# Rebalancing set-up and residual work across engines: row clearing, mask copies, low-part splits, and y store and reload in four pieces

A Trainium2 kernel in raw Bass, reviewed for correctness before it was run.

## The reference

~~~python
import numpy as np
import jax
import jax.numpy as jnp
def _softmax(x, axis=-1):
    return jax.nn.softmax(x, axis=axis)
def _gelu(x):
    return jax.nn.gelu(x, approximate=True)
def _silu(x):
    return jax.nn.silu(x)
def _sigmoid(x):
    return jax.nn.sigmoid(x)
def _layernorm(x, axis=-1, eps=1e-05):
    m = jnp.mean(x, axis=axis, keepdims=True)
    v = jnp.var(x, axis=axis, keepdims=True)
    return (x - m) / jnp.sqrt(v + eps)
def _scatter_add(tgt, idx, src, axis=0):
    return tgt.at[idx].add(src)
def _segment_sum(src, seg, n):
    return jax.ops.segment_sum(src, seg, n)
kernel_name = 'mk_seq_postln_d1_jaxref_r4_e8e808'
def setup_inputs(seed: int=0):
    np.random.seed(seed)
    _w = jnp.asarray
    def _L0_attn_setup():
        import jax, jax.numpy as jnp
        import numpy as np
        N_EMBD = 256
        N_HEAD = 16
        HEAD_SIZE = 64
        LN_EPS = 0.001
        key = jax.random.key(seed)
        ks = jax.random.split(key, 7)
        B, S, D, H, E = (4, 512, N_EMBD, N_HEAD, HEAD_SIZE)
        x = jax.random.normal(ks[0], (B, S, D), dtype=jnp.float32)
        scale = 1.0 / np.sqrt(D)
        Wq = jax.random.normal(ks[1], (H, D, E), dtype=jnp.float32) * scale
        Wk = jax.random.normal(ks[2], (H, D, E), dtype=jnp.float32) * scale
        Wv = jax.random.normal(ks[3], (H, D, E), dtype=jnp.float32) * scale
        Wo = jax.random.normal(ks[4], (H * E, D), dtype=jnp.float32) * scale
        gamma = jnp.ones((D,), dtype=jnp.float32)
        beta = jnp.zeros((D,), dtype=jnp.float32)
        return {'x': x, 'Wq': Wq, 'Wk': Wk, 'Wv': Wv, 'Wo': Wo, 'gamma': gamma, 'beta': beta}
    _L0_attn_in = _L0_attn_setup()
    def _L0_ffn_setup():
        import jax, jax.numpy as jnp
        import numpy as np
        DIM = 256
        HIDDEN = 768
        SCALE = 1.0 / 127.0
        def _dequant(w_int, dtype):
            return w_int.astype(dtype) * jnp.asarray(SCALE, dtype)
        key = jax.random.key(seed)
        k_x, k_g, k_u, k_d = jax.random.split(key, 4)
        x = jax.random.normal(k_x, (4, 512, DIM), dtype=jnp.float32)
        w_gate = jax.random.randint(k_g, (HIDDEN, DIM), -127, 128, dtype=jnp.int32)
        w_up = jax.random.randint(k_u, (HIDDEN, DIM), -127, 128, dtype=jnp.int32)
        w_down = jax.random.randint(k_d, (DIM, HIDDEN), -127, 128, dtype=jnp.int32)
        return {'x': x, 'w_gate': w_gate, 'w_up': w_up, 'w_down': w_down}
    _L0_ffn_in = _L0_ffn_setup()
    _d = {'L0_attn_x': _L0_attn_in['x'], 'L0_attn_Wq': _L0_attn_in['Wq'], 'L0_attn_Wk': _L0_attn_in['Wk'], 'L0_attn_Wv': _L0_attn_in['Wv'], 'L0_attn_Wo': _L0_attn_in['Wo'], 'L0_attn_gamma': _L0_attn_in['gamma'], 'L0_attn_beta': _L0_attn_in['beta'], 'L0_ffn_w_gate': _L0_ffn_in['w_gate'], 'L0_ffn_w_up': _L0_ffn_in['w_up'], 'L0_ffn_w_down': _L0_ffn_in['w_down']}
    _x0 = _d['L0_attn_x']
    _d['L0_attn_x'] = jax.random.normal(jax.random.fold_in(jax.random.key(seed), 1), (4, 1024, 256), dtype=_x0.dtype)
    del _x0
    return _d
def reference(L0_attn_x, L0_attn_Wq, L0_attn_Wk, L0_attn_Wv, L0_attn_Wo, L0_attn_gamma, L0_attn_beta, L0_ffn_w_gate, L0_ffn_w_up, L0_ffn_w_down):
    def _L0_attn_ref(x, Wq, Wk, Wv, Wo, gamma, beta):
        import jax, jax.numpy as jnp
        import numpy as np
        N_EMBD = 256
        N_HEAD = 16
        HEAD_SIZE = 64
        LN_EPS = 0.001
        B, S, D = x.shape
        H, _, E = Wq.shape
        q = jnp.einsum('bsd,hde->bhse', x, Wq)
        k = jnp.einsum('bsd,hde->bhse', x, Wk)
        v = jnp.einsum('bsd,hde->bhse', x, Wv)
        scores = jnp.einsum('bhse,bhte->bhst', q, k)
        causal = jnp.tril(jnp.ones((S, S), dtype=bool))
        scores = jnp.where(causal, scores / jnp.sqrt(jnp.float32(E)), jnp.float32(-jnp.inf))
        attn = jax.nn.softmax(scores, axis=-1)
        out = jnp.einsum('bhst,bhte->bhse', attn, v)
        heads = out.transpose(0, 2, 1, 3).reshape(B, S, H * E)
        y = x + heads @ Wo
        mu = jnp.mean(y, axis=-1, keepdims=True)
        var = jnp.mean(jnp.square(y - mu), axis=-1, keepdims=True)
        y = (y - mu) * jax.lax.rsqrt(var + LN_EPS) * gamma + beta
        return y
    def _L0_ffn_ref(x, w_gate, w_up, w_down):
        import jax, jax.numpy as jnp
        import numpy as np
        DIM = 256
        HIDDEN = 768
        SCALE = 1.0 / 127.0
        def _dequant(w_int, dtype):
            return w_int.astype(dtype) * jnp.asarray(SCALE, dtype)
        wg = _dequant(w_gate, x.dtype)
        wu = _dequant(w_up, x.dtype)
        wd = _dequant(w_down, x.dtype)
        gate = jnp.einsum('bsd,hd->bsh', x, wg)
        up = jnp.einsum('bsd,hd->bsh', x, wu)
        h = jax.nn.silu(gate) * up
        return jnp.einsum('bsh,dh->bsd', h, wd)
    x = L0_attn_x
    x = _layernorm(x + _L0_attn_ref(x, L0_attn_Wq, L0_attn_Wk, L0_attn_Wv, L0_attn_Wo, L0_attn_gamma, L0_attn_beta), axis=-1)
    x = _layernorm(x + _L0_ffn_ref(x, L0_ffn_w_gate, L0_ffn_w_up, L0_ffn_w_down), axis=-1)
    return x
_drawn_inputs = setup_inputs
def setup_inputs(seed=0):
    import zlib
    import numpy as np
    out = dict(_drawn_inputs(seed))
    spreads = {'L0_attn_gamma': (1.0, 0.2), 'L0_attn_beta': (0.0, 0.1)}
    factors = {}
    for name, (base, spread) in spreads.items():
        noise = np.random.default_rng([zlib.crc32(name.encode()), seed]).standard_normal(out[name].shape)
        drawn = base * np.exp(spread * noise) if base else spread * noise
        out[name] = jnp.asarray(drawn.astype(out[name].dtype))
    for name, factor in factors.items():
        out[name] = (out[name] * factor).astype(out[name].dtype)
    return out
~~~

## The kernel before

This version passed the check below.

Parts that the change does not touch are left out, as marked.

~~~python
import concourse.bass as bass
from concourse import mybir
from collections import namedtuple
from contextlib import ExitStack
F32 = mybir.dt.float32
F32R = mybir.dt.float32r
BF16 = mybir.dt.bfloat16
I32 = mybir.dt.int32
ALU = mybir.AluOpType
ACT = mybir.ActivationFunctionType
AX = mybir.AxisListType
P = 128
B, S, D = 4, 1024, 256
H, E = 16, 64
HID = 768
KD = D // P
QH = 4
NQ = H // QH
NIT = B * NQ
TT = S // P
CH = 512
LN_EPS_ATTN = 1e-3
LN_EPS = 1e-5
SCALE = float(E) ** -0.5
WSCALE = 1.0 / 127.0
MASKED = -1e30
LOWEST = -3e38
PIECES = [
# ... lines 29 to 34 left out
DIAG = {0: (0,), 2: (0, 3), 5: (0, 2), 7: (0,), 8: (0, 3)}
NS = len(PIECES)
NST = QH * NS
NG = NIT * NST
NH = NIT * QH
C0_DONE, C1_DONE = 6, 9
V_TILES = [(0, 1), (3, 6), (2, 4), (5, 7)]
V_LAST, V_FIRST = [4, 6, 8, 9], {0: 1, 2: 2, 5: 3, 8: 4}
MAXB = [
# ... lines 44 to 52 left out
PAIRED = 2
MDIAG = {0: (0, 3), 2: (1, 3), 3: (0, 3), 4: (3,), 6: (3,)}
MAX_LEAD = 13
T_LEAD = 3
LAG, RING = 2, 3
# ... lines 58 to 60 left out
    return NS + (NS + 1) * h + (1 if h < NH - 1 else 0)
P1_AT, P1_AT_FIRST = [-1, 1, 2, 3], [-5, -4, -3, -2]
WO_AT, WO_AT_LAST, WO_AT_END = [11, 13, 15, 21], [11, 13, 15, 16], [9, 10, 11, 12]
P0_AT = [17, 18, 19, 20]
V_AT, V_AT_FIRST = [32, 34, NST + 4, NST + 6], [24, 26, 28, 30]
LOAD_RAW_AT, RAW_HI_AT, RAW_LO_AT = [3, 4, 9, 10], [7, 8, 10, 12], [8, 9, 11, 13]
FFN_LOAD_AT, FFN_CONV_AT = [3 + 3 * j for j in range(9)], [5 + 3 * j for j in range(9)]
NORM_AT = [(20, 23), (18, 22)]
TAIL_LAG = NQ + 1
XTRA = NIT - TAIL_LAG
def tail_at(load, ln1, tr, up, down, store):
    return dict(LOAD=load, XB=ln1, LN1=ln1, LN1R=ln1 + 1, N1=ln1 + 2, GAM=ln1 + 3, ADD=ln1 + 4, LN2=ln1 + 5,
                LN2R=ln1 + 6, X2=ln1 + 7, TR=tr, X1=tr + 1, UP=up, GLU=[a + 1 for a in up], HL=[a + 2 for a in up],
                DOWN=down, Y2=[a + 1 for a in down], LN3=down[2] + 1, LN3R=down[2] + 2, OUT=down[2] + 3, STORE=store)
STEADY = tail_at(-5, -1, 7, [9, 23, 29], [12, 26, 32], 36)
LAST_A = tail_at(-5, -1, 7, [9, 18, 22], [12, 21, 25], 29)
LAST_B = tail_at(6, 10, 26, [28, 32, 36], [31, 35, 39], 43)
Tail = namedtuple("Tail", "xt x1h x1l th hh hl bk")
Stat = namedtuple("Stat", "st mv rs nb")
def build(nc, xT, x, wqkv, wo, wg, wu, wd, gamma, beta, out, yscr, rscr, wscr):
    ctx = ExitStack()
    with ctx:
        def sb(name, shape, dt=F32):
            return ctx.enter_context(nc.sbuf_tensor(name, shape, dt))
        def sem(name):
            return ctx.enter_context(nc.semaphore(name))
        WC = 3 * QH * E
        WH = WC // 2
# ... lines 89 to 93 left out
        VW = 3 * E
        VH, VL = sb("VH", [P, TT, 2, VW], F32R), sb("VL", [P, TT, 2, VW], F32R)
        pe_ = sb("probs", [P, 2, CH])
        ph, pl = sb("probs_hi", [P, RING, CH], F32R), sb("probs_lo", [P, RING, CH], F32R)
        HT = sb("heads_T", [P, 3, S])
# ... lines 99 to 119 left out
        bank = [ctx.enter_context(nc.psum_tensor(f"bank{i}", [P, CH], F32)) for i in range(8)]
# ... lines 121 to 133 left out
        T = [tail_set(0, [x_tail[:, :, :], x1h, x1l, th, hh, hl], misc)]
# ... lines 135 to 139 left out
        EXTRA = NQ
# ... lines 141 to 148 left out
        x_loaded, w_loaded0 = [sem(f"x_loaded{j}") for j in range(4)], [sem(f"w_loaded_first{j}") for j in range(4)]
        raw_loaded = [sem("raw_loaded0"), sem("raw_loaded1")]
        w_stored, w_loaded = sem("w_stored"), sem("w_loaded")
        q_dup, k_dup = [sem("q_dup0"), sem("q_dup1")], [sem("k_dup0"), sem("k_dup1")]
        max_row = [sem(f"max_row{n}") for n in range(QH)]
        sums_loaded, recip_stored, recip_bc = sem("sums_loaded"), sem("recip_stored"), sem("recip_bc_loaded")
        wo_loaded, y_stored, y_inited = sem("wo_loaded"), sem("y_stored"), sem("y_inited")
        tail_loaded = [sem(f"tail_loaded{g}") for g in range(NQ + 1)]
        out_stored, consts_loaded = sem("out_stored"), sem("consts_loaded")
        const_step, const_b, buf_init = sem("const_step"), sem("const_bf16"), sem("rows_initialised")
        v_init = sem("v_constants")
        pro_xhi, pro_xlo, pro_whi, pro_wlo = sem("prologue_x_hi"), sem("prologue_x_lo"), sem("prologue_w_hi"), sem("prologue_w_lo")
        raw_hi, raw_free = sem("raw_hi_done"), sem("raw_free")
        proj_mm, proj_hi, proj_lo = sem("proj_mm"), sem("proj_hi"), sem("proj_lo")
        v_mm, v_hi, v_lo = sem("v_mm"), sem("v_hi"), sem("v_lo")
        mx_mm, mx_read, mx_comb = sem("max_scores"), sem("max_read"), sem("max_combined")
# ... lines 165 to 171 left out
        DV = numbered(["st1a", "st1b", "mv1a", "mv1b", "st2a", "st2b", "mv2a", "mv2b", "x1lo"]
                      + [f"{k}{r}" for r in range(3) for k in ("tg", "hh", "h", "y2")] + ["st3a", "st3b", "mv3a", "mv3b"])
        PL = numbered(["xb", "e1", "r1", "m1", "s1", "gam", "add", "e2", "r2", "m2", "s2", "hl0", "hl1", "hl2",
                       "e3", "r3", "m3", "s3"])
        AC = numbered(["n1a", "n1b", "n2a", "n2b", "x1hi", "tanh0", "tanh1", "tanh2", "n3a", "n3b"])
        PEC = numbered(["tr", "g0", "u0", "d0", "g1", "u1", "d1", "g2", "u2", "d2"])
        ND, NP, NA, NPE = len(DV), len(PL), len(AC), len(PEC)
        def proj_unit(it, pair, u):
            return 8 * it + 4 * pair + u
        def raw_job(it, p):
            if it < NQ:
                return 4 * it + p
            return 4 * NQ + p if it == NQ else 4 * NQ + 9 + 4 * (it // NQ - 1) + p
        def hi_before(it):
            return 4 * it if it < NQ else 4 * NQ + 4 * (it // NQ - 1)
        def v_due(g, u):
# ... lines 188 to 196 left out
        def wo_due(g, u):
            it, s = divmod(g, NST)
            at = WO_AT_END if it == NIT else WO_AT_LAST if it == NIT - 1 else WO_AT
            return it - 1 if it >= 1 and s == at[u] else None
        def wo_bank(wi, u):
            return misc[(u + 1) % 2] if wi == NIT - 1 else misc[(1, 1, 0, 1)[u]]
        def has_pieces(it):
            return 0 <= it < NIT - 1 and (it < NQ or it % NQ == NQ - 1)
        def running(n):
            return NQ < n < NIT
        def tails(g):
            for n in range(XTRA + 1):
                it, gset, at = (NIT - 1, EXTRA, LAST_B) if n == XTRA else (n + TAIL_LAG, 0, LAST_A if n == XTRA - 1 else STEADY)
                if at["LOAD"] <= g - NST * it <= at["STORE"]:
                    yield (0 if gset else n), gset, g - NST * it, at
        def first_w(p):
            return y[:, :, :].rearrange("p t d -> p (t d)")[:, WH * p:WH * p + WH]
        def finals(g):
            return XTRA if g == 0 else 0
        FIRST, END = -19, NG + 14
        block = ctx.enter_context(nc.Block())
        @block.sync
        def _(sp):
            def bits(ap):
                return ap.bitcast(F32)
            def x_piece(b, p):
                return xT[b:b + 1, p % KD, :, CH * (p // KD):CH * (p // KD) + CH].rearrange("o p n -> (o p) n")
            def w_piece(quad, p):
                return wqkv[quad:quad + 1, p % KD, :, WH * (p // KD):WH * (p // KD) + WH].rearrange("o p n -> (o p) n")
            def raw_piece(it, p):
                nxt, j = it + 1, raw_job(it, p)
                if j > 1:
                    sp.wait_ge(raw_free, j - 1)
                if it < NQ - 1:
                    sp.dma_start(raw[:, j % 2, 0:WH], w_piece(nxt, p)).then_inc(raw_loaded[j % 2], 16)
                else:
                    sp.dma_start(raw[:, j % 2, :], x_piece(nxt // NQ, p)).then_inc(raw_loaded[j % 2], 16)
            def ffn_piece(p):
                j = raw_job(NQ, p)
                sp.wait_ge(raw_free, j - 1)
                src = (wg, wu, wd)[p // 3].rearrange("p a b -> p (a b)")[:, CH * (p % 3):CH * (p % 3) + CH]
                sp.dma_start(raw[:, j % 2, :].bitcast(I32), src).then_inc(raw_loaded[j % 2], 16)
            def store_w(quad):
                for n, W in enumerate((wh, wl)):
# ... lines 241 to 253 left out
            def dup_k(it, pair):
                a, b = 2 * pair, 2 * pair + 1
                sp.wait_ge(proj_hi, 2 * proj_unit(it, pair, 3) + 2)
                sp.dma_start(bits(K2[0:E, a, :]), bits(K1[0:E, a, :])).then_inc(k_dup[pair], 16)
                sp.dma_start(bits(K2[E:P, b, :]), bits(K1[E:P, b, :])).then_inc(k_dup[pair], 16)
            def max_to_row(h):
                n = h % QH
                sp.wait_ge(mx_read, mx_event_t(h) + 1)
                if h < QH:
                    sp.wait_ge(buf_init, 2 * (h // 2) + 1)
                row = E if n % 2 == 0 else 0
                sp.dma_start(bits(Q2[row:row + 1, n, :]).rearrange("o (j q) -> o j q", j=TT), bits(M8[:, h % 2, :])).then_inc(max_row[n], 16)
            def sums(h):
                sp.wait_ge(ht_copied, 2 * h + 2)
                if h:
                    sp.wait_ge(recip_done, h)
                src = HT[E:E + 1, h // 2 % 3, :] if h % 2 == 0 else rsum[0:1, :]
                sp.dma_start(S64[:, :], src.rearrange("o (a b) -> o a b", a=E)).then_inc(sums_loaded, 16)
            def recip_store(h):
                n = h % QH
# ... lines 274 to 281 left out
                sp.dma_start(RB[rows, :], rscr[n:n + 1, :].partition_broadcast(E).rearrange("e o n -> e (o n)")).then_inc(recip_bc, 16)
            def load_wo(it):
                if it:
                    sp.wait_ge(wo_mm, 4 * it)
                q = it % NQ
                sp.dma_start(WoS[:, :, :], wo[q:q + 1, :, :, :].rearrange("o r p d -> p (o r) d")).then_inc(wo_loaded, 16)
            def y_store(b):
                sp.wait_ge(y_added, 16 * b)
                if b > 1:
                    sp.wait_ge(tail_loaded[0], 32 * NQ * (b - 1))
                sp.dma_start(yscr.rearrange("(t p) d -> p t d", p=P), y[:, :, :]).then_inc(y_stored, 16)
            def y_init(b):
                if b:
                    sp.wait_ge(y_stored, 16 * b)
                sp.dma_start(y[:, :, :], x[b:b + 1, :, :].rearrange("o (t p) d -> p (o t) d", p=P)).then_inc(y_inited, 16)
            def x_load(tt, g):
                j = tt % NQ
                src = x[tt // NQ:tt // NQ + 1, 2 * P * j:2 * P * j + 2 * P, :].rearrange("o (t p) d -> p (o t) d", p=P)
                sp.dma_start(T[g].xt, src).then_inc(tail_loaded[g], 16)
            def tail_load(tt, g):
                if g == 0 and tt > 1:
                    sp.wait_ge(out_stored, 16 * (tt - 1))
                if g == 0 and tt:
                    sp.wait_ge(tpool[0], NP * (tt - 1) + PL["add"])
                if g == EXTRA:
                    sp.wait_ge(out_stored, 16 * (XTRA - 1))
                    sp.wait_ge(tpool[0], NP * (XTRA - 1) + PL["add"])
                j = tt % NQ
                sp.dma_start(rows_of(tt, g), yscr[2 * P * j:2 * P * j + 2 * P, :].rearrange("(t p) d -> p t d", p=P)).then_inc(tail_loaded[g], 16)
                x_load(tt, g)
            def tail_store(tt, n, g, final=False):
# ... lines 313 to 316 left out
            def step(g):
                it, s = divmod(g, NST)
                nxt = it + 1
                live = 0 <= it < NIT
                for n, gset, ts, at in tails(g):
                    if ts == at["STORE"]:
                        tail_store(XTRA if gset else n, n, gset)
                    if ts == at["LOAD"]:
                        tail_load(XTRA if gset else n, gset)
                if s == 2 and live:
                    dup_q(it, 1)
                if s == 3 and it >= 1:
                    sums(QH * it - 1)
                if has_pieces(it) and s in LOAD_RAW_AT:
                    raw_piece(it, LOAD_RAW_AT.index(s))
# ... lines 332 to 351 left out
                if s == 18 and 0 <= it < NQ - 1:
                    sp.wait_ge(raw_free, raw_job(it, 3) + 1)
                    store_w(nxt)
                if s == 19 and nxt < NIT:
                    dup_q(nxt, 0)
                if s == 21 and live:
                    sums(QH * it + 1)
                if s == 22 and nxt < NIT:
                    dup_k(nxt, 0)
                if s == 23 and live:
                    recip_store(QH * it + 1)
                    load_wo(it)
                    if it == 0:
                        y_init(0)
                    elif it % NQ == 0:
                        y_store(it // NQ)
                if s == 24 and live:
                    recip_load(QH * it + 1)
                if s == 25 and live:
                    max_to_row(QH * it + 3)
                if s == 28 and live and it and it % NQ == 0:
                    y_init(it // NQ)
                if s == 30 and live:
                    sums(QH * it + 2)
                if s == 32 and live:
                    recip_store(QH * it + 2)
                if s == 34 and nxt < NIT:
                    max_to_row(QH * nxt)
                if s == 35 and live:
                    recip_load(QH * it + 2)
                if g == NG - 10:
                    sp.wait_ge(tpool[EXTRA], PL["add"])
                    x_load(NIT - NQ, 0)
                    sp.wait_ge(wo_mm, 4 * (NIT - 1))
                    x_load(NIT - NQ + 1, 1)
                    x_load(NIT - NQ + 2, 2)
                    sp.wait_ge(raw_free, raw_job(NIT - 1 - NQ, 3) + 1)
                    x_load(NIT - NQ + 3, 3)
            for p in range(4):
                if p % 2 == 0:
                    for q in (p, p + 1):
                        sp.dma_start(HT[:, q % KD, CH * (q // KD):CH * (q // KD) + CH], x_piece(0, q)).then_inc(x_loaded[q], 16)
                    for q in (p, p + 1):
                        sp.dma_start(first_w(q), w_piece(0, q)).then_inc(w_loaded0[q], 16)
# ... lines 396 to 405 left out
        def _(pe):
            mm, tr = nc.tensor.matmul, nc.tensor.transpose
            def inputs_ready(it, u):
                if it == 0:
                    return
                if it <= NQ or it % NQ == 0:
                    pe.wait_ge(raw_free, raw_job(it - 1, 3 if u else 1) + 1)
                if it >= NQ:
                    pe.wait_ge(w_loaded, 32 * (it - NQ + 1))
# ... lines 415 to 464 left out
            def wo_unit(wi, u):
# ... lines 466 to 476 left out
                elif u == 1:
                    pe.wait_ge(y_added, 4 * wi + 1)
                elif u == 2:
                    if running(it):
# ... lines 481 to 483 left out
                elif it == NIT - 1:
                    pe.wait_ge(y_added, 4 * wi + 2)
                else:
                    pe.wait_ge(proj_lo, 2 * proj_unit(it + 1, 0, 2) + 2)
                if u == 0:
                    pe.wait_ge(wo_loaded, 16 * (wi + 1))
                if u % 2 == 0:
                    pe.wait_ge(ht_norm, 4 * wi + 3 + u // 2)
                bk = wo_bank(wi, u)
                for t in range(2):
                    tok = P * (2 * u + t)
                    for r in range(2):
                        last = mm(bk[:, D * t:D * t + D], HT[:, (2 * wi + r) % 3, tok:tok + P], WoS[:, r, :],
                                  start=(r == 0), stop=(r == 1))
                last.then_inc(wo_mm, 1)
            def max_bank(h, k):
                e, n = mx_event(h, k), h % QH
                if e >= 2:
                    pe.wait_ge(mx_read, e - 1)
                if e == 0:
                    pe.wait_ge(const_b, 1)
                if k == 0 and n % 2 == 0:
                    pe.wait_ge(proj_lo, 2 * proj_unit(h // QH, n // 2, 3) + 2)
# ... lines 507 to 512 left out
                if k not in MDIAG:
                    last.then_inc(mx_mm, 1)
            def max_mask(h, k):
                mm(blocks(mxb[mx_event(h, k) % 2], MDIAG[k]), identb[:, :], maskS[:, 0:len(MDIAG[k]), :],
                   start=False, stop=True).then_inc(mx_mm, 1)
            def max_transpose(h):
                e = mx_event_t(h)
                pe.wait_ge(mx_read, e - 1)
                pe.wait_ge(mx_comb, h + 1)
                tr(mxb[e % 2][0:TT, 0:P], mc[:, h % 2, :], identf[:, :]).then_inc(mx_mm, 1)
            def scores(g):
                h, k = divmod(g, NS)
                n = h % QH
                if g >= 2:
                    pe.wait_ge(hi_done, g - 1)
                if h < QH and k == 0:
                    pe.wait_ge(buf_init, 2 * (h // 2) + 2)
                if k == 0:
                    pe.wait_ge(max_row[n], 16 * (h // QH + 1))
                    pe.wait_ge(k_dup[n // 2], 32 * (h // QH + 1))
                bk = stb[g % 2]
                for KX, QX in ((K1, Q1), (K2, Q2)):
                    at = 0
# ... lines 536 to 539 left out
                if k not in DIAG:
                    last.then_inc(st_mm, 1)
            def scores_mask(g):
                k = g % NS
                mm(blocks(stb[g % 2], DIAG[k]), identb[:, :], maskT[:, 0:len(DIAG[k]), :], start=False, stop=True).then_inc(st_mm, 1)
            def pv(g):
                h, k = divmod(g, NS)
# ... lines 547 to 551 left out
                if g == 0:
                    pe.wait_ge(v_init, 1)
                pe.wait_ge(lo_done, g + 1)
                v0 = E * (n % 2)
                for t, (VX, px) in enumerate(((VH, ph), (VH, pl), (VL, ph))):
                    at = 0
                    for i, q0, cols in PIECES[k]:
# ... lines 559 to 562 left out
                        at += cols
                last.then_inc(pv_mm, 1)
            def t_transpose(n, g, final=False):
                pe.wait_ge(tact[g], NA * n + AC["n2b"])
                bk = T[g].bk[1]
                if final:
# ... lines 569 to 572 left out
                    if g == 2:
                        pe.wait_ge(hi_done, NG)
                    if g == 3:
                        pe.wait_ge(ht_copied, 2 * NH)
# ... lines 577 to 662 left out
        def _(act):
            A = nc.scalar.activation
# ... lines 665 to 718 left out
            def t_x1(n, g):
                act.wait_ge(tpe[g], NPE * n + PEC["tr"])
                A(T[g].x1h[:, :, :], two(T[g].bk[1][:, :]), ACT.Copy).then_inc(tact[g], 1)
            def t_tanh(n, r, g):
                act.wait_ge(tpe[g], NPE * n + PEC[f"u{r}"])
                if r:
                    act.wait_ge(tpool[g], NP * n + PL[f"hl{r - 1}"])
                A(T[g].th[:, :, :], two(T[g].bk[0][:, :]), ACT.Tanh, scale=0.5 * WSCALE).then_inc(tact[g], 1)
            def step(g):
# ... lines 728 to 757 left out
            def stage_x(p):
                act.wait_ge(x_loaded[p], 16)
                cols = slice(CH * (p // KD), CH * (p // KD) + CH)
                A(xh[:, p % KD, cols], HT[:, p % KD, cols], ACT.Copy).then_inc(pro_xhi, 1)
            def stage_w(p):
                act.wait_ge(w_loaded0[p], 16)
                A(wh[:, p % KD, WH * (p // KD):WH * (p // KD) + WH], first_w(p), ACT.Copy).then_inc(pro_whi, 1)
            for p in (0, 2):
                stage_x(p)
                stage_x(p + 1)
                stage_w(p)
                stage_w(p + 1)
            for g in range(FIRST, END):
                step(g)
            for g in range(NQ):
                t_norm(finals(g), 1, g, final=True)
            for g in range(NQ):
                t_norm(finals(g), 2, g, final=True)
            for g in range(NQ):
# ... lines 777 to 779 left out
                    t_tanh(finals(g), r, g)
            for g in range(NQ):
                t_norm(finals(g), 3, g, final=True)
        @block.vector
        def _(dve):
            V = nc.vector
            def zero_rows(pair):
                for X in (Q2, K2):
                    V.memset(X[E:P, 2 * pair, :].bitcast(F32), 0.0)
                    last = V.memset(X[0:E, 2 * pair + 1, :].bitcast(F32), 0.0)
                last.then_inc(buf_init, 1)
            def ones_rows(pair):
                dve.wait_ge(buf_init, 2 * pair + 1)
                V.memset(K2[E:E + 1, 2 * pair, :].bitcast(F32), 1.0)
                V.memset(K2[0:1, 2 * pair + 1, :].bitcast(F32), 1.0).then_inc(buf_init, 1)
            def proj_rest(it, pair, u):
                c, kind = u % 2, u // 2
                n = 2 * proj_unit(it, pair, u)
                cols = slice(CH * c, CH * c + CH)
                bk = misc[(u + 1) % 2]
                for hd, rows in ((0, slice(0, E)), (1, slice(E, P))):
                    hx = 2 * pair + hd
                    dve.wait_ge(proj_hi, n + hd + 1)
                    if kind == 0:
                        V.scalar_tensor_tensor(Q2[rows, hx, cols], bk[rows, :], SCALE,
                                               Q1[rows, hx, cols].bitcast(F32), ALU.mult, ALU.subtract).then_inc(proj_lo, 1)
                    else:
                        other = slice(E, P) if hd == 0 else slice(0, E)
                        V.tensor_tensor(K1[other, hx, cols], bk[rows, :],
                                        K1[rows, hx, cols].bitcast(F32), ALU.subtract).then_inc(proj_lo, 1)
            def v_rest(it, u):
                dve.wait_ge(v_hi, 8 * it + 2 * u + 2)
                for t, i in enumerate(V_TILES[u]):
                    src = misc[(u + 1) % 2][:, 2 * P * t:2 * P * t + 2 * P].rearrange("p (r a e) -> p r a e", r=2, a=2)
                    last = V.tensor_tensor(v_heads(VL, i), src, v_heads(VH, i).bitcast(F32), ALU.subtract)
                last.then_inc(v_lo, 1)
            def max_bank(h, k):
                e = mx_event(h, k)
                dve.wait_ge(mx_mm, e + 1)
                if k == 0 and h:
                    dve.wait_ge(mx_comb, h)
                bk = mxb[e % 2]
                if k == PAIRED:
                    both = mp[:, :, :].rearrange("p j c -> p (j c)")[:, 2:16:9]
                    V.reduce_max(both, bk[:, :].rearrange("p (a b) -> p a b", a=2), AX.X).then_inc(mx_read, 1)
                else:
                    at = 0
                    for j, k0, cols in MAXB[k]:
                        c = k0 // CH
                        last = V.reduce_max(mp[:, j, c:c + 1], bk[:, at:at + cols], AX.X)
                        at += cols
                    last.then_inc(mx_read, 1)
                if k == NS - 1:
                    dve.wait_ge(mx_read, e + 1)
                    if h >= 2:
                        dve.wait_ge(mx_mm, mx_event_t(h - 2) + 1)
                    V.reduce_max(mc[:, h % 2, :], mp[:, :, :], AX.X).then_inc(mx_comb, 1)
            def max_row8(h):
                e = mx_event_t(h)
                dve.wait_ge(mx_mm, e + 1)
                if h >= 2:
                    dve.wait_ge(max_row[(h - 2) % QH], 16 * ((h - 2) // QH + 1))
                V.tensor_scalar(M8[:, h % 2, :], mxb[e % 2][0:TT, 0:P], -1.0, None, ALU.mult).then_inc(mx_read, 1)
            def recip(h):
                dve.wait_ge(sums_loaded, 16 * (h + 1))
                if h:
                    dve.wait_ge(recip_stored, 16 * h)
                V.reciprocal(R64[:, :], S64[:, :]).then_inc(recip_done, 1)
            def y_add(wi, u):
                dve.wait_ge(wo_mm, 4 * wi + u + 1)
                if u == 0:
                    dve.wait_ge(y_inited, 16 * (wi // NQ + 1))
                yy = y[:, 2 * u:2 * u + 2, :]
                V.tensor_tensor(yy, two(wo_bank(wi, u)[:, :]), yy, ALU.add).then_inc(y_added, 1)
            def own(n, key, g):
                dve.wait_ge(tdve[g], ND * n + DV[key])
            def stats(n, x2, r, g):
                for t in range(2):
# ... lines 858 to 862 left out
            def t_ln1(n, g, final=False):
                if final:
                    dve.wait_ge(y_added, 4 * (NIT - 1) + g + 1)
                else:
                    dve.wait_ge(tail_loaded[g], 32 * (n + 1))
                stats(n, rows_of(n, g, final), 1, g)
            def t_ln2(n, g, final=False):
                dve.wait_ge(tpool[g], NP * n + PL["add"])
                stats(n, rows_of(n, g, final), 2, g)
            def t_x1lo(n, g):
                dve.wait_ge(tact[g], NA * n + AC["x1hi"])
                V.tensor_tensor(T[g].x1l[:, :, :], two(T[g].bk[1][:, :]), T[g].x1h[:, :, :].bitcast(F32), ALU.subtract).then_inc(tdve[g], 1)
            def t_glu(n, r, g):
                dve.wait_ge(tact[g], NA * n + AC[f"tanh{r}"])
                V.scalar_tensor_tensor(T[g].th[:, :, :], T[g].th[:, :, :], 1.0, two(T[g].bk[0][:, :]), ALU.add, ALU.mult).then_inc(tdve[g], 1)
                own(n, f"tg{r}", g)
                V.tensor_tensor(T[g].hh[:, :, :], two(T[g].bk[1][:, :]), T[g].th[:, :, :], ALU.mult).then_inc(tdve[g], 1)
                V.tensor_tensor(T[g].th[:, :, :], two(T[g].bk[1][:, :]), T[g].th[:, :, :], ALU.mult).then_inc(tdve[g], 1)
            def t_y2(n, r, g, final=False):
                dve.wait_ge(tpe[g], NPE * n + PEC[f"d{r}"])
                if r:
                    own(n, f"y2{r - 1}", g)
# ... lines 885 to 889 left out
            def step(g):
# ... lines 891 to 908 left out
                        proj_rest(nxt, 0, u)
                    if v_due(g - 1, u) is not None:
                        v_rest(v_due(g - 1, u), u)
                h, k = divmod(g - (C1_DONE + LAG + 2), NS)
                if k == 0 and 0 <= h < NH:
                    recip(h)
                if g == 5:
                    zero_rows(1)
                if g == 7:
                    ones_rows(1)
                for n, gset, ts, at in tails(g):
                    if ts == at["LN1"]:
                        t_ln1(n, gset)
                    if ts == at["LN2"]:
                        t_ln2(n, gset)
                    if ts == at["X1"]:
                        t_x1lo(n, gset)
                    if ts in at["GLU"]:
                        t_glu(n, at["GLU"].index(ts), gset)
                    if ts == at["LN3"]:
                        t_ln3(n, gset)
            V.memset(mp[:, :, :], LOWEST)
            zero_rows(0)
            for p in range(4):
                dve.wait_ge(pro_xhi, p + 1)
                cols = slice(CH * (p // KD), CH * (p // KD) + CH)
                V.tensor_tensor(xl[:, p % KD, cols], HT[:, p % KD, cols], xh[:, p % KD, cols].bitcast(F32), ALU.subtract).then_inc(pro_xlo, 1)
            dve.wait_ge(const_step, 9)
            for a in range(2):
                V.tensor_copy(maskT[:, a, :], mraw[:, 0:P])
                V.tensor_copy(maskS[:, a, :], mraw[:, P:2 * P])
            V.tensor_copy(identb[:, :], identf[:, :]).then_inc(const_b, 1)
            ones_rows(0)
            for g in range(FIRST, END):
                step(g)
            for g in range(NQ):
                t_ln1(finals(g), g, final=True)
            for g in range(NQ):
                t_ln2(finals(g), g, final=True)
# ... lines 948 to 953 left out
                    t_y2(finals(g), r, g, final=True)
            for g in range(NQ):
                t_ln3(finals(g), g, final=True)
        @block.gpsimd
        def _(pool):
            G = nc.gpsimd
            def raw_piece(it, p):
                pool.wait_ge(raw_hi, hi_before(it) + p + 1)
                r = raw[:, raw_job(it, p) % 2, :]
                if it < NQ - 1:
                    cols = slice(WH * (p // KD), WH * (p // KD) + WH)
                    G.tensor_tensor(wl[:, p % KD, cols], r[:, 0:WH], wh[:, p % KD, cols].bitcast(F32), ALU.subtract).then_inc(raw_free, 1)
                else:
                    cols = slice(CH * (p // KD), CH * (p // KD) + CH)
                    G.tensor_tensor(xl[:, p % KD, cols], r, xh[:, p % KD, cols].bitcast(F32), ALU.subtract).then_inc(raw_free, 1)
            def ffn_piece(p):
                j = raw_job(NQ, p)
                pool.wait_ge(raw_loaded[j % 2], 16 * (j // 2 + 1))
                G.tensor_copy((Wg, Wu, Wd)[p // 3][:, CH * (p % 3):CH * (p % 3) + CH], raw[:, j % 2, :].bitcast(I32)).then_inc(raw_free, 1)
            def probs_lo(g):
                pool.wait_ge(hi_done, g + 1)
                G.tensor_tensor(pl[:, g % RING, :], pe_[:, g % 2, :], ph[:, g % RING, :].bitcast(F32), ALU.subtract).then_inc(lo_done, 1)
            def norm(pair, half):
                cols = slice(CH * half, CH * half + CH)
                if half == 0:
                    pool.wait_ge(recip_bc, 16 * (2 * pair + 2))
                G.tensor_tensor(HT[:, pair % 3, cols], HT[:, pair % 3, cols], RB[:, cols], ALU.mult).then_inc(ht_norm, 1)
            def own(n, key, g):
                pool.wait_ge(tpool[g], NP * n + PL[key])
            def one(ap):
                return ap.rearrange("p t o -> p (t o)")
            def rstd(n, eps, r, g):
                pool.wait_ge(tdve[g], ND * n + DV[f"mv{r}b"])
                G.tensor_tensor(stat(n, g).rs, one(stat(n, g).mv[:, :, 1:2]), eps[:, :], ALU.add).then_inc(tpool[g], 1)
                own(n, f"e{r}", g)
# ... lines 989 to 994 left out
            def t_xb(n, g, loads=None):
                pool.wait_ge(tail_loaded[g], 32 * (n + 1) if loads is None else loads)
                pool.wait_ge(consts_loaded, 32)
                G.tensor_tensor(T[g].xt, T[g].xt, over_rows(bt), ALU.add).then_inc(tpool[g], 1)
            def t_gamma(n, g, final=False):
                pool.wait_ge(tact[g], NA * n + AC["n1b"])
                G.tensor_tensor(rows_of(n, g, final), rows_of(n, g, final), over_rows(gm), ALU.mult).then_inc(tpool[g], 1)
            def t_add(n, g, final=False):
                own(n, "gam", g)
                G.tensor_tensor(rows_of(n, g, final), rows_of(n, g, final), T[g].xt, ALU.add).then_inc(tpool[g], 1)
            def t_hl(n, r, g):
                pool.wait_ge(tdve[g], ND * n + DV[f"h{r}"])
                G.tensor_tensor(T[g].hl[:, :, :], T[g].th[:, :, :], T[g].hh[:, :, :].bitcast(F32), ALU.subtract).then_inc(tpool[g], 1)
            def step(g):
                it, s = divmod(g, NST)
                if has_pieces(it) and s in RAW_LO_AT:
                    raw_piece(it, RAW_LO_AT.index(s))
                if it == NQ and s in FFN_CONV_AT:
                    ffn_piece(FFN_CONV_AT.index(s))
                for half in range(2):
                    for r in range(2):
                        i, rest = divmod(g - NS * (2 * r + 1) - NORM_AT[r][half], NST)
                        if rest == 0 and 0 <= i < NIT:
# ... lines 1018 to 1033 left out
                if 0 <= g < NG:
                    probs_lo(g)
            G.memset(identf[:, :], 0.0).then_inc(const_step, 1)
            G.memset(mraw[:, 0:2 * P], 0.0).then_inc(const_step, 1)
            G.memset(halves[:, :], -0.5).then_inc(const_step, 1)
            G.memset(ones_[:, :], -1.0).then_inc(const_step, 1)
            G.memset(eps_attn[:, :], LN_EPS_ATTN).then_inc(const_step, 1)
            G.memset(eps_ln[:, :], LN_EPS).then_inc(const_step, 1)
            pool.wait_ge(const_step, 6)
            G.affine_select(out=identf[:, :], in_=identf[:, :], compare_op=ALU.not_equal, fill=1.0, base=0,
                            pattern=[[-1, P]], channel_multiplier=1).then_inc(const_step, 1)
            G.affine_select(out=mraw[:, 0:P], in_=mraw[:, 0:P], compare_op=ALU.is_ge, fill=MASKED, base=0,
                            pattern=[[1, P]], channel_multiplier=-1).then_inc(const_step, 1)
            G.affine_select(out=mraw[:, P:2 * P], in_=mraw[:, P:2 * P], compare_op=ALU.is_ge, fill=MASKED, base=0,
                            pattern=[[-1, P]], channel_multiplier=1).then_inc(const_step, 1)
            pool.wait_ge(const_step, 9)
            for p in range(4):
                pool.wait_ge(pro_whi, p + 1)
                cols = slice(WH * (p // KD), WH * (p // KD) + WH)
                G.tensor_tensor(wl[:, p % KD, cols], first_w(p), wh[:, p % KD, cols].bitcast(F32), ALU.subtract).then_inc(pro_wlo, 1)
            G.memset(VH[:, :, :, E:2 * E].bitcast(F32), 1.0)
            G.memset(VL[:, :, :, E:2 * E].bitcast(F32), 0.0).then_inc(v_init, 1)
            for g in range(FIRST, END):
                step(g)
            for g in range(NQ):
                t_xb(finals(g), g, loads=32 * finals(g) + 16)
            for g in range(NQ):
                rstd(finals(g), eps_attn, 1, g)
            for g in range(NQ):
# ... lines 1063 to 1071 left out
def kernel(L0_attn_x, L0_attn_Wq, L0_attn_Wk, L0_attn_Wv, L0_attn_Wo, L0_attn_gamma, L0_attn_beta,
# ... lines 1073 to 1092 left out
    aps = {k: nc.dram_tensor(k, a.shape, mybir.dt.from_np(a.dtype), kind="ExternalInput").ap() for k, a in arrays.items()}
    out = nc.dram_tensor("out", (B, S, D), F32, kind="ExternalOutput").ap()
    yscr = nc.dram_tensor("y_scratch", (S, D), F32, kind="Internal").ap()
    rscr = nc.dram_tensor("recip_scratch", (QH, S), F32, kind="Internal").ap()
    wscr = nc.dram_tensor("w_scratch", (NQ, 2, P, KD, 3 * QH * E), F32, kind="Internal").ap()
# ... lines 1098 to 1102 left out
~~~

## The change

The change takes load off busy engines and shortens blocking DMA waits. The low-part subtraction of staged inputs moves from GpSimd to the Vector engine, the mask and identity copies move to the Scalar engine, and GpSimd clears the pair-1 pad rows and writes all ones rows before the main loop. The residual buffer `y` is stored and reloaded in four two-row-tile pieces with one semaphore each. The normalisation steps shift later, and tail loads are issued after the other transfers of their step.

~~~diff
--- before.py
+++ after.py
@@ -63,10 +63,11 @@
 WO_AT, WO_AT_LAST, WO_AT_END = [11, 13, 15, 21], [11, 13, 15, 16], [9, 10, 11, 12]
 P0_AT = [17, 18, 19, 20]
 V_AT, V_AT_FIRST = [32, 34, NST + 4, NST + 6], [24, 26, 28, 30]
 LOAD_RAW_AT, RAW_HI_AT, RAW_LO_AT = [3, 4, 9, 10], [7, 8, 10, 12], [8, 9, 11, 13]
+Y_STORE_AT, Y_INIT_AT = [26, 27, 28, 29], [28, 29, 30, 31]
 FFN_LOAD_AT, FFN_CONV_AT = [3 + 3 * j for j in range(9)], [5 + 3 * j for j in range(9)]
-NORM_AT = [(20, 23), (18, 22)]
+NORM_AT = [(22, 24), (19, 23)]
 TAIL_LAG = NQ + 1
 XTRA = NIT - TAIL_LAG
 def tail_at(load, ln1, tr, up, down, store):
     return dict(LOAD=load, XB=ln1, LN1=ln1, LN1R=ln1 + 1, N1=ln1 + 2, GAM=ln1 + 3, ADD=ln1 + 4, LN2=ln1 + 5,
@@ -151,12 +152,14 @@
         w_stored, w_loaded = sem("w_stored"), sem("w_loaded")
         q_dup, k_dup = [sem("q_dup0"), sem("q_dup1")], [sem("k_dup0"), sem("k_dup1")]
         max_row = [sem(f"max_row{n}") for n in range(QH)]
         sums_loaded, recip_stored, recip_bc = sem("sums_loaded"), sem("recip_stored"), sem("recip_bc_loaded")
-        wo_loaded, y_stored, y_inited = sem("wo_loaded"), sem("y_stored"), sem("y_inited")
+        wo_loaded = sem("wo_loaded")
+        y_stored, y_inited = [sem(f"y_stored{j}") for j in range(NQ)], [sem(f"y_inited{j}") for j in range(NQ)]
         tail_loaded = [sem(f"tail_loaded{g}") for g in range(NQ + 1)]
         out_stored, consts_loaded = sem("out_stored"), sem("consts_loaded")
-        const_step, const_b, buf_init = sem("const_step"), sem("const_bf16"), sem("rows_initialised")
+        const_step, const_b = sem("const_step"), sem("const_bf16")
+        zeros, rows_set = [sem("rows_cleared0"), sem("rows_cleared1")], sem("rows_set")
         v_init = sem("v_constants")
         pro_xhi, pro_xlo, pro_whi, pro_wlo = sem("prologue_x_hi"), sem("prologue_x_lo"), sem("prologue_w_hi"), sem("prologue_w_lo")
         raw_hi, raw_free = sem("raw_hi_done"), sem("raw_free")
         proj_mm, proj_hi, proj_lo = sem("proj_mm"), sem("proj_hi"), sem("proj_lo")
@@ -212,9 +215,9 @@
         def first_w(p):
             return y[:, :, :].rearrange("p t d -> p (t d)")[:, WH * p:WH * p + WH]
         def finals(g):
             return XTRA if g == 0 else 0
-        FIRST, END = -19, NG + 14
+        FIRST, END = -19, NG + 15
         block = ctx.enter_context(nc.Block())
         @block.sync
         def _(sp):
             def bits(ap):
@@ -259,9 +262,9 @@
             def max_to_row(h):
                 n = h % QH
                 sp.wait_ge(mx_read, mx_event_t(h) + 1)
                 if h < QH:
-                    sp.wait_ge(buf_init, 2 * (h // 2) + 1)
+                    sp.wait_ge(zeros[h // 2], 1)
                 row = E if n % 2 == 0 else 0
                 sp.dma_start(bits(Q2[row:row + 1, n, :]).rearrange("o (j q) -> o j q", j=TT), bits(M8[:, h % 2, :])).then_inc(max_row[n], 16)
             def sums(h):
                 sp.wait_ge(ht_copied, 2 * h + 2)
@@ -284,17 +287,18 @@
                 if it:
                     sp.wait_ge(wo_mm, 4 * it)
                 q = it % NQ
                 sp.dma_start(WoS[:, :, :], wo[q:q + 1, :, :, :].rearrange("o r p d -> p (o r) d")).then_inc(wo_loaded, 16)
-            def y_store(b):
+            def y_store(b, j):
                 sp.wait_ge(y_added, 16 * b)
                 if b > 1:
                     sp.wait_ge(tail_loaded[0], 32 * NQ * (b - 1))
-                sp.dma_start(yscr.rearrange("(t p) d -> p t d", p=P), y[:, :, :]).then_inc(y_stored, 16)
-            def y_init(b):
+                sp.dma_start(yscr[2 * P * j:2 * P * j + 2 * P, :].rearrange("(t p) d -> p t d", p=P), y[:, 2 * j:2 * j + 2, :]).then_inc(y_stored[j], 16)
+            def y_init(b, j):
                 if b:
-                    sp.wait_ge(y_stored, 16 * b)
-                sp.dma_start(y[:, :, :], x[b:b + 1, :, :].rearrange("o (t p) d -> p (o t) d", p=P)).then_inc(y_inited, 16)
+                    sp.wait_ge(y_stored[j], 16 * b)
+                src = x[b:b + 1, 2 * P * j:2 * P * j + 2 * P, :].rearrange("o (t p) d -> p (o t) d", p=P)
+                sp.dma_start(y[:, 2 * j:2 * j + 2, :], src).then_inc(y_inited[j], 16)
             def x_load(tt, g):
                 j = tt % NQ
                 src = x[tt // NQ:tt // NQ + 1, 2 * P * j:2 * P * j + 2 * P, :].rearrange("o (t p) d -> p (o t) d", p=P)
                 sp.dma_start(T[g].xt, src).then_inc(tail_loaded[g], 16)
@@ -320,10 +324,8 @@
                 live = 0 <= it < NIT
                 for n, gset, ts, at in tails(g):
                     if ts == at["STORE"]:
                         tail_store(XTRA if gset else n, n, gset)
-                    if ts == at["LOAD"]:
-                        tail_load(XTRA if gset else n, gset)
                 if s == 2 and live:
                     dup_q(it, 1)
                 if s == 3 and it >= 1:
                     sums(QH * it - 1)
@@ -360,24 +362,25 @@
                     dup_k(nxt, 0)
                 if s == 23 and live:
                     recip_store(QH * it + 1)
                     load_wo(it)
-                    if it == 0:
-                        y_init(0)
-                    elif it % NQ == 0:
-                        y_store(it // NQ)
                 if s == 24 and live:
                     recip_load(QH * it + 1)
                 if s == 25 and live:
                     max_to_row(QH * it + 3)
-                if s == 28 and live and it and it % NQ == 0:
-                    y_init(it // NQ)
+                if live and it and it % NQ == 0 and s in Y_STORE_AT:
+                    y_store(it // NQ, Y_STORE_AT.index(s))
+                if live and it % NQ == 0 and s in Y_INIT_AT:
+                    y_init(it // NQ, Y_INIT_AT.index(s))
                 if s == 30 and live:
                     sums(QH * it + 2)
                 if s == 32 and live:
                     recip_store(QH * it + 2)
                 if s == 34 and nxt < NIT:
                     max_to_row(QH * nxt)
+                for n, gset, ts, at in tails(g):
+                    if ts == at["LOAD"]:
+                        tail_load(XTRA if gset else n, gset)
                 if s == 35 and live:
                     recip_load(QH * it + 2)
                 if g == NG - 10:
                     sp.wait_ge(tpool[EXTRA], PL["add"])
@@ -525,9 +528,9 @@
                 n = h % QH
                 if g >= 2:
                     pe.wait_ge(hi_done, g - 1)
                 if h < QH and k == 0:
-                    pe.wait_ge(buf_init, 2 * (h // 2) + 2)
+                    pe.wait_ge(rows_set, 5)
                 if k == 0:
                     pe.wait_ge(max_row[n], 16 * (h // QH + 1))
                     pe.wait_ge(k_dup[n // 2], 32 * (h // QH + 1))
                 bk = stb[g % 2]
@@ -766,8 +769,13 @@
                 stage_x(p)
                 stage_x(p + 1)
                 stage_w(p)
                 stage_w(p + 1)
+            act.wait_ge(const_step, 9)
+            for a in range(2):
+                A(maskT[:, a, :], mraw[:, 0:P], ACT.Copy)
+                A(maskS[:, a, :], mraw[:, P:2 * P], ACT.Copy)
+            A(identb[:, :], identf[:, :], ACT.Copy).then_inc(const_b, 1)
             for g in range(FIRST, END):
                 step(g)
             for g in range(NQ):
                 t_norm(finals(g), 1, g, final=True)
@@ -782,17 +790,8 @@
                 t_norm(finals(g), 3, g, final=True)
         @block.vector
         def _(dve):
             V = nc.vector
-            def zero_rows(pair):
-                for X in (Q2, K2):
-                    V.memset(X[E:P, 2 * pair, :].bitcast(F32), 0.0)
-                    last = V.memset(X[0:E, 2 * pair + 1, :].bitcast(F32), 0.0)
-                last.then_inc(buf_init, 1)
-            def ones_rows(pair):
-                dve.wait_ge(buf_init, 2 * pair + 1)
-                V.memset(K2[E:E + 1, 2 * pair, :].bitcast(F32), 1.0)
-                V.memset(K2[0:1, 2 * pair + 1, :].bitcast(F32), 1.0).then_inc(buf_init, 1)
             def proj_rest(it, pair, u):
                 c, kind = u % 2, u // 2
                 n = 2 * proj_unit(it, pair, u)
                 cols = slice(CH * c, CH * c + CH)
@@ -812,8 +811,17 @@
                 for t, i in enumerate(V_TILES[u]):
                     src = misc[(u + 1) % 2][:, 2 * P * t:2 * P * t + 2 * P].rearrange("p (r a e) -> p r a e", r=2, a=2)
                     last = V.tensor_tensor(v_heads(VL, i), src, v_heads(VH, i).bitcast(F32), ALU.subtract)
                 last.then_inc(v_lo, 1)
+            def raw_piece(it, p):
+                dve.wait_ge(raw_hi, hi_before(it) + p + 1)
+                r = raw[:, raw_job(it, p) % 2, :]
+                if it < NQ - 1:
+                    cols = slice(WH * (p // KD), WH * (p // KD) + WH)
+                    V.tensor_tensor(wl[:, p % KD, cols], r[:, 0:WH], wh[:, p % KD, cols].bitcast(F32), ALU.subtract).then_inc(raw_free, 1)
+                else:
+                    cols = slice(CH * (p // KD), CH * (p // KD) + CH)
+                    V.tensor_tensor(xl[:, p % KD, cols], r, xh[:, p % KD, cols].bitcast(F32), ALU.subtract).then_inc(raw_free, 1)
             def max_bank(h, k):
                 e = mx_event(h, k)
                 dve.wait_ge(mx_mm, e + 1)
                 if k == 0 and h:
@@ -846,10 +854,10 @@
                     dve.wait_ge(recip_stored, 16 * h)
                 V.reciprocal(R64[:, :], S64[:, :]).then_inc(recip_done, 1)
             def y_add(wi, u):
                 dve.wait_ge(wo_mm, 4 * wi + u + 1)
-                if u == 0:
-                    dve.wait_ge(y_inited, 16 * (wi // NQ + 1))
+                if wi % NQ == 0:
+                    dve.wait_ge(y_inited[u], 16 * (wi // NQ + 1))
                 yy = y[:, 2 * u:2 * u + 2, :]
                 V.tensor_tensor(yy, two(wo_bank(wi, u)[:, :]), yy, ALU.add).then_inc(y_added, 1)
             def own(n, key, g):
                 dve.wait_ge(tdve[g], ND * n + DV[key])
@@ -911,12 +919,10 @@
                         v_rest(v_due(g - 1, u), u)
                 h, k = divmod(g - (C1_DONE + LAG + 2), NS)
                 if k == 0 and 0 <= h < NH:
                     recip(h)
-                if g == 5:
-                    zero_rows(1)
-                if g == 7:
-                    ones_rows(1)
+                if has_pieces(it) and s in RAW_LO_AT:
+                    raw_piece(it, RAW_LO_AT.index(s))
                 for n, gset, ts, at in tails(g):
                     if ts == at["LN1"]:
                         t_ln1(n, gset)
                     if ts == at["LN2"]:
@@ -927,19 +933,16 @@
                         t_glu(n, at["GLU"].index(ts), gset)
                     if ts == at["LN3"]:
                         t_ln3(n, gset)
             V.memset(mp[:, :, :], LOWEST)
-            zero_rows(0)
+            for X in (Q2, K2):
+                V.memset(X[E:P, 0, :].bitcast(F32), 0.0)
+                last = V.memset(X[0:E, 1, :].bitcast(F32), 0.0)
+            last.then_inc(zeros[0], 1)
             for p in range(4):
                 dve.wait_ge(pro_xhi, p + 1)
                 cols = slice(CH * (p // KD), CH * (p // KD) + CH)
                 V.tensor_tensor(xl[:, p % KD, cols], HT[:, p % KD, cols], xh[:, p % KD, cols].bitcast(F32), ALU.subtract).then_inc(pro_xlo, 1)
-            dve.wait_ge(const_step, 9)
-            for a in range(2):
-                V.tensor_copy(maskT[:, a, :], mraw[:, 0:P])
-                V.tensor_copy(maskS[:, a, :], mraw[:, P:2 * P])
-            V.tensor_copy(identb[:, :], identf[:, :]).then_inc(const_b, 1)
-            ones_rows(0)
             for g in range(FIRST, END):
                 step(g)
             for g in range(NQ):
                 t_ln1(finals(g), g, final=True)
@@ -956,17 +959,8 @@
                 t_ln3(finals(g), g, final=True)
         @block.gpsimd
         def _(pool):
             G = nc.gpsimd
-            def raw_piece(it, p):
-                pool.wait_ge(raw_hi, hi_before(it) + p + 1)
-                r = raw[:, raw_job(it, p) % 2, :]
-                if it < NQ - 1:
-                    cols = slice(WH * (p // KD), WH * (p // KD) + WH)
-                    G.tensor_tensor(wl[:, p % KD, cols], r[:, 0:WH], wh[:, p % KD, cols].bitcast(F32), ALU.subtract).then_inc(raw_free, 1)
-                else:
-                    cols = slice(CH * (p // KD), CH * (p // KD) + CH)
-                    G.tensor_tensor(xl[:, p % KD, cols], r, xh[:, p % KD, cols].bitcast(F32), ALU.subtract).then_inc(raw_free, 1)
             def ffn_piece(p):
                 j = raw_job(NQ, p)
                 pool.wait_ge(raw_loaded[j % 2], 16 * (j // 2 + 1))
                 G.tensor_copy((Wg, Wu, Wd)[p // 3][:, CH * (p % 3):CH * (p % 3) + CH], raw[:, j % 2, :].bitcast(I32)).then_inc(raw_free, 1)
@@ -1006,10 +1000,8 @@
                 pool.wait_ge(tdve[g], ND * n + DV[f"h{r}"])
                 G.tensor_tensor(T[g].hl[:, :, :], T[g].th[:, :, :], T[g].hh[:, :, :].bitcast(F32), ALU.subtract).then_inc(tpool[g], 1)
             def step(g):
                 it, s = divmod(g, NST)
-                if has_pieces(it) and s in RAW_LO_AT:
-                    raw_piece(it, RAW_LO_AT.index(s))
                 if it == NQ and s in FFN_CONV_AT:
                     ffn_piece(FFN_CONV_AT.index(s))
                 for half in range(2):
                     for r in range(2):
@@ -1052,8 +1044,21 @@
                 cols = slice(WH * (p // KD), WH * (p // KD) + WH)
                 G.tensor_tensor(wl[:, p % KD, cols], first_w(p), wh[:, p % KD, cols].bitcast(F32), ALU.subtract).then_inc(pro_wlo, 1)
             G.memset(VH[:, :, :, E:2 * E].bitcast(F32), 1.0)
             G.memset(VL[:, :, :, E:2 * E].bitcast(F32), 0.0).then_inc(v_init, 1)
+            pool.wait_ge(v_init, 1)
+            G.memset(Q2[E:P, 2, :].bitcast(F32), 0.0)
+            G.memset(K2[E:P, 2, :].bitcast(F32), 0.0).then_inc(rows_set, 1)
+            pool.wait_ge(rows_set, 1)
+            G.memset(Q2[0:E, 3, :].bitcast(F32), 0.0)
+            G.memset(K2[0:E, 3, :].bitcast(F32), 0.0).then_inc(zeros[1], 1)
+            pool.wait_ge(zeros[0], 1)
+            pool.wait_ge(zeros[1], 1)
+            for n in range(0, QH, 2):
+                G.memset(K2[E:E + 1, n, :].bitcast(F32), 1.0).then_inc(rows_set, 1)
+                pool.wait_ge(rows_set, n + 2)
+                G.memset(K2[0:1, n + 1, :].bitcast(F32), 1.0).then_inc(rows_set, 1)
+                pool.wait_ge(rows_set, n + 3)
             for g in range(FIRST, END):
                 step(g)
             for g in range(NQ):
                 t_xb(finals(g), g, loads=32 * finals(g) + 16)
~~~

## The check

The check is the build for the chip, then a run in the instruction-level simulator with its race detector on. The run must end, and the outputs must be finite and agree with the reference within bounds. The ways it can end:

A. it passes
B. a data race: two accesses to the same memory (SBUF, PSUM or DRAM) that nothing orders, a PSUM bank conflict among them
C. a semaphore race: a wait that different increments can meet, or an increment or clear that is not ordered with a wait and can change what the wait sees
D. deadlock or hang: instructions wait on each other for ever, whether the build finds the cycle, the simulator stops, or the run times out
E. NaN or inf turns up in an output or on the way
F. wrong values: finite, but they differ from the reference by more than the check allows
G. a read of memory that was never written or still holds another tile's data, or an access out of bounds
H. the build refuses the kernel: no space, an operand or instruction that the hardware rules do not allow, or a check of the builder such as low-precision accumulation
I. the chip stops the program with an error

## The review, before the run

Constants: `NS` = 10, `NST` = 40, `NIT` = 16, `NG` = 640, `NQ` = 4.

**`raw_free`, least trusted.** It now has two producers: Vector in `raw_piece` (jobs 0-15, 25-32) and GpSimd in `ffn_piece` (jobs 16-24). A count could therefore be met by the wrong engine.
- 15 to 16: GpSimd cannot run job 16 until SP loads it at it=4, s=3. SP has by then passed `dup_q(nxt, 0)` at it=3, s=19. That transfer needs the it=4 projections, and the column-1 projection waits for `raw_job(3, 3) + 1` = 16. At that wait only Vector's 16 increments can exist.
- So job 17's `raw_free >= 16` cannot let its load overwrite slot 1 while job 15 is still reading it.
- 24 to 25: SP issues job 25 at it=7, s=3, after `sums(27)`. That waits on `ht_copied`, hence on PV, hence on `lo_done` increments GpSimd makes long after job 24.
- The total is 16+9+4+4 = 33, and the last wait, `raw_job(11, 3) + 1`, is 33.

**Vector `raw_piece`, deadlock.**
- Scalar's high parts come at s = 7, 8, 10, 12, and Vector's low parts at 8, 9, 11, 13.
- SP's loads at s = 9, 10 need Vector's s = 8, 9. Scalar's s = 10, 12 need those loads. Every edge points backward in the schedule.
- `recip` at s=13 needs SP's `sums`, which is behind the s=10 load and behind nothing Vector still owes.
- Overwriting `wl` and `xl` is guarded as before, through `raw_hi`.

**Pad rows.**
- Vector clears heads 0 and 1 and increments `zeros[0]`. GpSimd clears heads 2 and 3, waiting whenever the partition half changes.
- `rows_set` is 1 after head 2. The ones loop gives 2, 3 for n=0 and 4, 5 for n=2, matching the waits `n + 2` and `n + 3`. PE waits for 5.
- The ones rows come after both `zeros` waits, so they follow the clears on either engine.
- `max_to_row` waits on `zeros[h // 2]`. `zeros[1]` follows the wait on `rows_set` 1, so `Q2[E:P, 2]` is covered too.
- Projections and `dup_k` write the opposite partition halves, so earlier clearing does not overlap them.

**Masks.** Scalar waits for `const_step` 9, which GpSimd reaches before it waits on `pro_whi`, so there is no cycle. `const_b` sits on the last copy. PE waits for it at event 0, which also covers `identf`. If `mraw` shares storage with a later buffer (its allocation is not shown), later writers come after Scalar's own progress or PE's `const_b` wait. -1e30 remains finite in bf16.

**`y` pieces.**
- `y_store(b, j)` runs at s = 26-29 for it = 4, 8, 12, after `y_added >= 16 * b`.
- `y_init(b, j)` at s = 28-31 waits for `y_stored[j] >= 16 * b`. At s=28, store 2 is issued before init 0.
- `tail_load` has no direct store wait. SP has passed all four `y_stored` waits by s=31, and the first load of that batch is at s=35.
- The yscr overwrite at b=2 waits for 128 on `tail_loaded[0]`, four tails of 32 issued by it=7, s=35. At b=3 it waits for 256.
- `y_add` waits per `u` when `wi % NQ == 0`, and program order covers the other quads. The slices `2 * j:2 * j + 2` match on both sides.
- `y_init(0, j)` comes after the staged weights in `y` have been consumed, and later than before.

**Normalisation.**
- Steps are now 40i+32, +34, +49, +53, still in `ht_norm` order.
- Output projection u=0 at s=11 follows s=9, and u=2 at s=15 follows s=13.
- At the end, PE at NG+11 waits for GpSimd at NG+13. GpSimd has no PE-dependent work then, since the extra tail ends at NG+3. 653 is inside the range ending at NG+15.
- The `RB` reload at s=35 comes after s=34. Its guard is in unshown lines, but there is no sign that it uses `NORM_AT`.

**Tail loads.** The move stays within one step. The extra load at it=15, s=6 still finds `out_stored` 160 and tail 10's add reachable.

**Other.** `mp`'s memset is ordered through `proj_lo`, PE and `mx_mm`. Subtraction dtypes match the existing `xl` prologue. About eight semaphores are added.

Chances: A 0.86, B 0.05, C 0.03, D 0.03, E 0.005, F 0.01, G 0.005, H 0.01, I 0.
Forecast: A

## The result

The version passed the check. It also gave the right result on a Trainium2 chip.

## An earlier try

An earlier version of this change deadlocked:

~~~text
DeadlockException: Deadlock detected!
simulate(): machine quiescent with 73 timeline(s) still parked — deadlock:
  core 0 I-11946: parked on DeviceAcquire { device: Engine { engine: PE, component: WAIT_STAGE }, role: OTHER, parts: DeviceParts { mask: 65535, mode: 0 } }
  core 0 I-11946: parked on SemWait { wait: SyncWait { sync_type: semaphore, id: 167, ant_name: Some("heads_normed"), wait_mode: sem_ge_imm, wait_value: Some(64), wait_reg: None }, receive_overhead_ns: 29 }
  core 0 I-11947: parked on DeviceAcquire { device: Engine { engine: PE, component: WAIT_STAGE }, role: OTHER, parts: DeviceParts { mask: 65535, mode: 0 } }
  core 0 I-11948: parked on DeviceAcquire { device: Engine { engine: PE, component: WAIT_STAGE }, role: OTHER, parts: DeviceParts { mask: 65535, mode: 0 } }
  core 0 I-11949: parked on DeviceAcquire { device: Engine { engine: PE, component: WAIT_STAGE }, role: OTHER, parts: DeviceParts { mask: 65535, mode: 0 } }
  core 0 I-11951: parked on DeviceAcquire { device: Engine { engine: PE, component: WAIT_STAGE }, role: OTHER, parts: DeviceParts { mask: 65535, mode: 0 } }
[cut]
~~~

From that version to this one:

~~~diff
--- before.py
+++ after.py
@@ -210,19 +210,19 @@
         def tails(g):
             for n in range(XTRA + 1):
                 it, gset, at = (NIT - 1, EXTRA, LAST_B) if n == XTRA else (n + TAIL_LAG, 0, LAST_A if n == XTRA - 1 else STEADY)
                 if at["LOAD"] <= g - NST * it <= at["STORE"]:
                     yield (0 if gset else n), gset, g - NST * it, at
         def first_w(p):
             return y[:, :, :].rearrange("p t d -> p (t d)")[:, WH * p:WH * p + WH]
         def finals(g):
             return XTRA if g == 0 else 0
-        FIRST, END = -19, NG + 14
+        FIRST, END = -19, NG + 15
         block = ctx.enter_context(nc.Block())
         @block.sync
         def _(sp):
             def bits(ap):
                 return ap.bitcast(F32)
             def x_piece(b, p):
                 return xT[b:b + 1, p % KD, :, CH * (p // KD):CH * (p // KD) + CH].rearrange("o p n -> (o p) n")
             def w_piece(quad, p):
                 return wqkv[quad:quad + 1, p % KD, :, WH * (p // KD):WH * (p // KD) + WH].rearrange("o p n -> (o p) n")
~~~

## Why

**The normalisation tail is the place an earlier try decides.** GpSimd normalises when `g - NS * (2 * r + 1) - NORM_AT[r][half]` is a multiple of `NST`. `NS` can be read off the schedule. `sums(QH * it - 1)` runs at s=3, `sums(QH * it + 1)` at s=21 and `sums(QH * it + 2)` at s=30, so heads are nine steps apart. A causal 1024-token head also has 4608 score columns in 128-row blocks, which is nine banks of 512. Hence `NS` = 9, `NST` = 36, `NG` = 576.

For the last trip, i=15, r=1, half=1, the step is 540 + 27 + 23 = 590 = NG+14. The old value 22 gave 589. With `END = NG + 14` the loop stops after 589, so the 64th increment of `ht_norm` is never issued. On PE, `4 * wi + 3 + u // 2` equals 64 only for wi=15, u=2, which stands at step NG+11. GpSimd's missing increment belongs to step NG+14, so PE waits for an instruction that does not exist. The tool shows PE parked on `heads_normed` at 64. `FIRST, END = -19, NG + 15` brings step 590 into the loop, and that is the only difference to the passing version.

Once issued, the increment is reachable. The extra tail's last step is 540 + 43 = 583, and `probs_lo` stops at `NG`, so in the lines shown GpSimd has only the normalisations at 586 and 590 left after that in the step loop. The first of them waits on `recip_bc`, which leads back through `sums` to the last head's PV and not to this output projection. In the steady state, u=0 at s=11 and u=2 at s=15 now follow normalisation at s=10 and s=14.

**`raw_free` has two producers.** Vector signals jobs 0-15 and 25-32, GpSimd 16-24. Before job 16 is loaded, SP has passed `dup_k(nxt, 0)` of it=3. Its wait on `proj_hi` depends on projections behind `pe.wait_ge(raw_free, raw_job(it - 1, 3 if u else 1) + 1)`, a wait for 16 that Vector alone can have met. Job 25 comes after `sums(27)`, which depends on GpSimd's later `lo_done` increments. A hand-over without such a barrier would let one engine's increment stand for the other's unfinished job (not run).

**Pad rows.** `pool.wait_ge(zeros[0], 1)` and `pool.wait_ge(zeros[1], 1)` put the ones after both engines' clears. `rows_set` goes 1, then 2, 3, 4, 5, matching `n + 2`, `n + 3` and PE's 5. Without the `zeros[0]` wait, Vector's clear could erase a ones row or race with it (not run).

**`y` in pieces.** `y_init(b, j)` waits for `y_stored[j]` at 16b, and piece j is stored b times by then. Vector waits on `y_inited[u]` at 16(b+1) in each batch's first unit group; program order covers the rest. The first tail load is at step 175, it=4, s=31. It reads only piece 0 of `yscr`, whose store was awaited at s=28.

**Masks.** Scalar waits for `const_step` 9, which GpSimd reaches before it waits for Scalar's `pro_whi`, so no cycle arises.

**Not settled.** That the `RB` reload stays behind the later normalisation, and that nothing overlaps `mraw` too early, rests on the clean run and not on a line quoted here. No run shows whether moving the tail load lower in its step was needed.

## On a chip

This version also gave the right result on a Trainium2 chip, though one right run does not settle what depends on timing. A simulator pass alone may not speak for the hang that the Trainium skill's "VectorE: DVE Perf Modes" page describes for two SBUF inputs starting in different quadrants; by the code, the moved `raw_piece` subtractions read full-height tiles that start in the same quadrant.

## The review in hindsight

The forecast was right. What decided it was closing `raw_free`, the pad-row counts and the `y` pieces line by line, and, apart from the tail-load steps in the `y` argument, they do not depend on the piece count.

The real flaw is "Constants: `NS` = 10, `NST` = 40". It was assumed, and the printed calls contradict it: `sums` at s = 3, 21, 30 and `max_to_row` at s = 25, 34 put heads nine steps apart. The steps built on it are therefore wrong. "GpSimd at NG+13" is really NG+14, "first load of that batch is at s=35" is really s=31, and the normalisation steps are 36i+31, +33, +46, +50.

The worst effect is on "653 is inside the range ending at NG+15". With ten pieces, 653 is also inside a range ending at NG+14, so the same sum would have cleared the earlier version that deadlocked. With nine, the last step is 590, the loop to NG+14 stops at 589, and the new `END` has no step to spare.

For the tail load, the closing argument "passed all four `y_stored` waits by s=31" still holds, but only because the load now stands after `y_init` in the same step; the piece it reads was awaited earlier anyway.

## What to carry to other kernels

When a step offset in a software-pipelined schedule grows, recompute the last trip's step against the exclusive loop bound: here one step more lost the final increment and hung a consumer on another engine. Take the period from printed evidence, such as the spacing of calls for successive heads, before using it in any sum. When work moves to another engine and shares a counting semaphore with the old one, find at each hand-over the wait that proves every earlier increment came from the earlier producer.
